# A change to a kernel

A Trainium2 kernel in raw Bass. Each change is traced through the code before it is run; then its result is given, and at the end why.

## The inputs

From the reference program:

~~~python
kernel_name = 'mk_conv_preact_d1_conv_nchw256_r4_00f009'
_drawn_inputs = setup_inputs
def setup_inputs(seed: int=0):
    np.random.seed(seed)
    _w = jnp.asarray
    def _rec_inputs():
        import jax
        import jax.numpy as jnp
        _gk = jax.random.key(seed)
        x = -0.0002091 + 1 * jax.random.normal(jax.random.fold_in(_gk, 1), (32, 64, 56, 56), jnp.float32)
        return x
    x = _rec_inputs()
    def _L0_conv_setup():
        import jax, jax.numpy as jnp
        import numpy as np
        BOUND = 1.0
        key = jax.random.key(seed)
        kx, kw = jax.random.split(key)
        x = jax.random.normal(kx, (32, 64, 56, 56), dtype=jnp.float32)
        fan_in = 64 * 3 * 3
        fan_out = 64 * 3 * 3
        std = 2.0 * np.sqrt(2.0 / (fan_in + fan_out))
        W = jax.random.normal(kw, (64, 64, 3, 3), dtype=jnp.float32) * std
        return {'x': x, 'W': W}
    _L0_conv_all = _L0_conv_setup()
    _L0_conv_in = {k: v for k, v in _L0_conv_all.items() if k in ('W',)}
    del _L0_conv_all
    return {'x': x, 'L0_conv_W': _L0_conv_in['W']}
def setup_inputs(seed=0):
    import zlib
    import numpy as np
    out = dict(_drawn_inputs(seed))
    spreads = {}
    factors = {}
    for name, (base, spread) in spreads.items():
        noise = np.random.default_rng([zlib.crc32(name.encode()), seed]).standard_normal(out[name].shape)
        drawn = base * np.exp(spread * noise) if base else spread * noise
        out[name] = jnp.asarray(drawn.astype(out[name].dtype))
    for name, factor in factors.items():
        out[name] = (out[name] * factor).astype(out[name].dtype)
    return out
~~~

## The kernel

This version passes the check below. Lines that stand in the diff are not repeated here, as marked.

~~~python
from contextlib import ExitStack
import concourse.bass as bass
from concourse import mybir
F32 = mybir.dt.float32
F16 = mybir.dt.float16
ALU = mybir.AluOpType
ACT = mybir.ActivationFunctionType
# ... lines 8 to 18 stand in the diff
    assert 2 * C == 128 and CO == C and C // GROUPS == 2 and KH == KW == 3
# ... lines 20 to 52 stand in the diff
        def sb(name, shape, dt):
            return ctx.enter_context(nc.sbuf_tensor(name, shape, dt))
# ... lines 55 to 81 stand in the diff
        ident_step = sem("ident_step")
# ... lines 83 to 443 stand in the diff
            pe.wait_ge(w_step, 2)
            for t in range(TAPS):
                for lanes in (LOW, HIGH):
                    mm = pe.matmul(psum[lanes, t // 8, (t % 8) * CO:(t % 8 + 1) * CO],
                                   w_sign[:, t, :], ident[:], start=True, stop=True)
# ... lines 449 to 487 stand in the diff
    import concourse.bacc as _bacc
    from concourse import mybir as _mybir
    from concourse.bass_utils import run_bass_kernel_spmd as _run
    nc = _bacc.Bacc("TRN2", target_bir_lowering=False, num_devices=1)
    arrays, args = {}, []
    for name in _INS:
        a = _np.ascontiguousarray(inputs[name])
        arrays[f"in_{name}_dram"] = a
        args.append(nc.dram_tensor(f"in_{name}_dram", a.shape, _mybir.dt.from_np(a.dtype), kind="ExternalInput").ap())
    shape = tuple(inputs["x"].shape)
    args.append(nc.dram_tensor("out_0_dram", shape, _mybir.dt.float32, kind="ExternalOutput").ap())
    conv_preact_kernel(nc, *args)
    r = _run(nc, [arrays], core_ids=[0])
    return r.results[0]["out_0_dram"]
~~~

## The check

Each version is built for the chip and then run in the instruction-level simulator with its race detector on. The run must end, and the outputs must be finite and agree with the reference within bounds. A version can fail by a data race, a semaphore race, a deadlock, NaN or inf, wrong values, a read of memory that it has not written, or a refusal by the build. The simulator fills memory that was never written with NaN and refuses most reads of bytes that still belong to an earlier tile.

## Change 1, to the kernel above

~~~diff
--- before.py
+++ after.py
@@ -8,11 +8,11 @@
 GROUPS = 32
 EPS = 1e-5
 SCALE = 2.0 ** 9
-XRING = 4
-ORING = 4
-TRING = 2
+XRING = 8
+HRING = 3
 NRING = 2
-WARM_UP = 25
+AHEAD = 5
+WARM_UP = 24
 def conv_preact_kernel(nc: bass.Bass, x: bass.AP, w: bass.AP, out: bass.AP):
     B, C, H, W = x.shape
     CO, _, KH, KW = w.shape
@@ -20,33 +20,21 @@
     assert (C // GROUPS) * H * W * SCALE ** 2 < 65504.0 ** 2
     PAIRS = B // 2
     HW = H * W
-    BR = 8
+    TAPS = KH * KW
+    BR = 7
     BN = BR * W
     NB = H // BR
-    TAPS = KH * KW
-    GR = [range(0, 2), range(2, 4), range(4, 6), range(6, 7)]
-    NG = len(GR)
-    PARTS = [range(0, 2), range(2, NG)]
-    NP = len(PARTS)
+    assert NB == 8 and BN <= 512
+    CUTS = [0, 15, 29, 43, 56]
+    CHUNKS = list(zip(CUTS[:-1], CUTS[1:]))
+    NC = len(CHUNKS)
+    SN = 8 * W
+    NS = HW // SN
+    PARTS = [range(0, 4), range(4, NS)]
     PARTS0 = [range(0, 2), range(2, 4), range(4, 5), range(5, 6), range(6, 7)]
-    def elements(blocks):
-        return slice(blocks[0] * BN, (blocks[-1] + 1) * BN)
-    def part_of(groups):
-        return slice(GR[groups[0]][0] * BN, (GR[groups[-1]][-1] + 1) * BN)
-    assert BN <= 512 and H % BR == 0 and GR[-1][-1] == PARTS0[-1][-1] == NB - 1
-    assert PAIRS % XRING == 0 and PAIRS > XRING and XRING % TRING == 0 and TRING == NRING
-    assert ORING == XRING
-    FIRST = [(0, 9), (9, 17), (17, 25), (25, 41), (41, 56)]
-    REST = [(0, 14), (14, 28), (28, 42), (42, 56)]
-    NF, NR = len(FIRST), len(REST)
-    POOL_B = [3, 2]
-    EARLY = [NF - 1, 2]
-    def chunks(first):
-        return FIRST if first else REST
-    def chunks_done(pair, c, first):
-        return c + 1 if first else (pair - 1) * NR + NF + c + 1
-    def chunk_of_row(row, first):
-        return next(c for c, (a, b) in enumerate(chunks(first)) if a <= row < b)
+    assert PAIRS % XRING == 0 and (PAIRS - 1) % HRING == 0
+    HI_OF_FIRST = 3
+    LO_OF_FIRST = 2
     x_pairs = x.rearrange("(n b) c h w -> n (b c) (h w)", b=2)
     out_pairs = out.rearrange("(n b) c h w -> n (b c) (h w)", b=2)
     with ExitStack() as ctx:
@@ -55,27 +43,26 @@
         def sem(name):
             return ctx.enter_context(nc.semaphore(name))
         xbuf = sb("xbuf", [128, XRING, HW], F32)
-        obuf = sb("obuf", [128, ORING, HW], F32)
         xnorm = sb("xnorm", [128, NRING, HW], F32)
-        halves = sb("halves", [128, TRING, 2, HW], F16)
+        his = sb("his", [128, HRING, HW], F16)
+        los = sb("los", [128, HRING, HW], F16)
+        moved = sb("moved", [128, 2, BN], F32)
         w_raw = sb("w_raw", [CO, C * TAPS], F32)
         w_pos = sb("w_pos", [CO, C * TAPS], F32)
         w_sign = sb("w_sign", [CO, TAPS, C], F16)
         w_taps = sb("w_taps", [128, TAPS, CO], F16)
         ident = sb("ident", [CO, CO], F16)
-        stats = sb("stats", [128, 2, NB, 6], F32)
-        own = sb("own", [128, 2], F32)
-        other = sb("other", [128, 2], F32)
-        half_mean, neg_mean, half_var, apart, within, var, std, inv, dev = [
-            sb(name, [128, 1], F32) for name in
-            ("half_mean", "neg_mean", "half_var", "apart", "within", "var", "std", "inv", "dev")]
+        stats = sb("stats", [128, 2, 2 * NS, 6], F32)
+        group = sb("group", [128, 2], F32)
+        var, std, inv, dev = [sb(name, [128, 1], F32) for name in ("var", "std", "inv", "dev")]
         coef = sb("coef", [128, XRING, 2], F32)
         zero = sb("zero", [128, 1], F32)
+        small = sb("small", [128, 1], F32)
         warm = sb("warm", [128, 1], F32)
         psum = ctx.enter_context(nc.psum_tensor("psum", [128, 8, 512], F32))
         x0_loaded = [sem(f"x0_loaded{h}") for h in range(len(PARTS0))]
-        loaded = [[sem(f"loaded{s}_{h}") for h in range(NP)] for s in range(XRING)]
-        stored = [[sem(f"stored{s}_{h}") for h in range(NP)] for s in range(ORING)]
+        loaded = [[sem(f"loaded{s}_{h}") for h in range(len(PARTS))] for s in range(XRING)]
+        stored = [[sem(f"stored{s}_{g}") for g in range(2)] for s in range(XRING)]
         last_stored = sem("last_stored")
         w_loaded = sem("w_loaded")
         w_step = sem("w_step")
@@ -83,361 +70,297 @@
         zero_ready = sem("zero_ready")
         w_turned = sem("w_turned")
         w_ready = sem("w_ready")
-        blocks_ready = sem("blocks_ready")
+        stats_ready = sem("stats_ready")
         coef_step = sem("coef_step")
-        var_ready = sem("var_ready")
+        group_ready = sem("group_ready")
         std_ready = sem("std_ready")
         coef_ready = sem("coef_ready")
-        xnorm_early = sem("xnorm_early")
+        xnorm_first = sem("xnorm_first")
         xnorm_ready = sem("xnorm_ready")
+        hi_first = sem("hi_first")
         hi_ready = sem("hi_ready")
-        hi_a_ready = sem("hi_a_ready")
-        lo_a_first = sem("lo_a_first")
-        lo_a_ready = sem("lo_a_ready")
-        lo_b_ready = sem("lo_b_ready")
+        lo_first = sem("lo_first")
+        lo_ready = sem("lo_ready")
         conv_done = sem("conv_done")
-        evacuated = sem("evacuated")
+        straight0 = sem("straight0")
+        evacuated1 = sem("evacuated1")
+        moved_ready = sem("moved_ready")
+        added = sem("added")
+        LOW, HIGH, ALL = slice(0, 64), slice(64, 128), slice(0, 128)
         def rows(t, a, b):
             return t[:, a * W:b * W].rearrange("p (h w) -> p h w", w=W)
-        def half_rows(img, slot, lanes, a, b):
-            return rows(halves[lanes, slot, img, :], a, b)
-        LOW, HIGH, ALL = slice(0, 64), slice(64, 128), slice(0, 128)
-        def loads_done(it, s):
-            return 16 * (it + 1) if s else 16 * it
-        def early_done(pair, c):
-            return sum(EARLY[:pair]) + c + 1
+        def xnorm_done(pair, c):
+            return c - 1 if pair == 0 else 2 + (pair - 1) * NC + c + 1
+        def hi_done(pair, c):
+            return max(c, 1) if pair == 0 else HI_OF_FIRST + (pair - 1) * NC + c + 1
+        def lo_done(pair, c):
+            return c - 1 if pair == 0 else LO_OF_FIRST + (pair - 1) * NC + c + 1
+        def x_blocks(lanes, s, g, odd):
+            half = xbuf[lanes, s, g * 4 * BN:(g + 1) * 4 * BN]
+            return half.rearrange("p (k o m) -> p k o m", k=2, o=2)[:, :, odd, :]
+        def psum_blocks(lanes, g, odd):
+            banks = psum[lanes, 4 * g:4 * g + 4, 0:BN]
+            return banks.rearrange("p (k o) m -> p k o m", o=2)[:, :, odd, :]
         block = ctx.enter_context(nc.Block())
         @block.sync
         def _(sp):
             sp.dma_start(w_raw[:], w.rearrange("o c h w -> o (c h w)")).then_inc(w_loaded, 16)
-            for h, blocks in enumerate(PARTS0):
-                part = elements(blocks)
+            for h, pieces in enumerate(PARTS0):
+                part = slice(pieces[0] * SN, (pieces[-1] + 1) * SN)
                 sp.dma_start(xbuf[:, 0, part], x_pairs[0][:, part]).then_inc(x0_loaded[h], 16)
-            for s in range(1, XRING):
-                for h, groups in enumerate(PARTS):
-                    part = part_of(groups)
-                    sp.dma_start(xbuf[:, s, part], x_pairs[s][:, part]).then_inc(loaded[s][h], 16)
-            def store(pair, s, groups, done):
-                sp.wait_ge(evacuated, pair * NG + groups[-1] + 1)
-                part = part_of(groups)
-                sp.dma_start(out_pairs[pair][:, part], obuf[:, s, part]).then_inc(done, 16)
-            def store_and_load(pair, it, s, first=False):
-                if not (first and s < 2):
-                    for h in range(NP):
-                        sp.wait_ge(stored[(s - 2) % ORING][h], 16 * (it + 1) if s >= 2 else 16 * it)
-                for h, groups in enumerate(PARTS):
-                    part = part_of(groups)
-                    sp.wait_ge(evacuated, pair * NG + groups[-1] + 1)
-                    sp.dma_start(xbuf[:, s, part], x_pairs[pair + XRING][:, part]).then_inc(loaded[s][h], 16)
-                    store(pair, s, groups, stored[s][h])
+            def load(pair):
+                s = pair % XRING
+                for h, pieces in enumerate(PARTS):
+                    part = slice(pieces[0] * SN, (pieces[-1] + 1) * SN)
+                    if pair >= XRING:
+                        for g in range(2):
+                            sp.wait_ge(stored[s][g], 16 * (pair // XRING))
+                    sp.dma_start(xbuf[:, s, part], x_pairs[pair][:, part]).then_inc(loaded[s][h], 16)
+            def store(pair, g):
+                s = pair % XRING
+                part = slice(g * 4 * BN, (g + 1) * 4 * BN)
+                if g == 0:
+                    sp.wait_ge(straight0, pair + 1)
+                    sp.wait_ge(added, pair + 1)
+                else:
+                    sp.wait_ge(evacuated1, 3 * (pair + 1))
+                sp.dma_start(out_pairs[pair][:, part], xbuf[:, s, part]).then_inc(stored[s][g], 16)
+            for pair in range(1, AHEAD):
+                load(pair)
+            for pair in range(PAIRS - 1):
+                if pair + AHEAD < PAIRS:
+                    load(pair + AHEAD)
+                store(pair, 0)
+                store(pair, 1)
+            last = PAIRS - 1
+            s = last % XRING
+            store(last, 0)
+            def out_blocks(lanes, odd):
+                half = out_pairs[last][lanes, 4 * BN:8 * BN]
+                return half.rearrange("p (k o m) -> p k o m", k=2, o=2)[:, :, odd, :]
+            sp.wait_ge(evacuated1, 3 * last + 1)
+            sp.dma_start(out_blocks(ALL, 0), x_blocks(ALL, s, 1, 0)).then_inc(last_stored, 16)
+            sp.wait_ge(evacuated1, 3 * last + 2)
+            sp.dma_start(out_blocks(LOW, 1), x_blocks(LOW, s, 1, 1)).then_inc(last_stored, 16)
+            sp.wait_ge(evacuated1, 3 * last + 3)
+            sp.dma_start(out_blocks(HIGH, 1), x_blocks(HIGH, s, 1, 1)).then_inc(last_stored, 16)
             for s in range(XRING):
-                store_and_load(s, 0, s, first=True)
-            with sp.Fori(1, PAIRS // XRING - 1) as it:
-                for s in range(XRING):
-                    store_and_load(it * XRING + s, it, s)
-            for s in range(XRING):
-                pair = PAIRS - XRING + s
+                sp.wait_ge(stored[s][0], 16 * (PAIRS // XRING))
                 if s < XRING - 1:
-                    for h, groups in enumerate(PARTS):
-                        store(pair, s, groups, stored[s][h])
-                else:
-                    for g in range(NG):
-                        store(pair, s, [g], last_stored)
-            sp.wait_ge(last_stored, 16 * NG)
-            for s in range(XRING):
-                for h in range(NP):
-                    pairs_stored = PAIRS // XRING - (s == XRING - 1)
-                    sp.wait_ge(stored[s][h], 16 * pairs_stored)
-        def lo_a_done(pair, c, first):
-            return chunks_done(pair, c, first) - 1
+                    sp.wait_ge(stored[s][1], 16 * (PAIRS // XRING))
+            sp.wait_ge(stored[XRING - 1][1], 16 * (PAIRS // XRING - 1))
+            sp.wait_ge(last_stored, 3 * 16)
         @block.gpsimd
         def _(pool):
             nc.gpsimd.memset(ident[:], 0.0).then_inc(ident_step, 1)
             pool.wait_ge(ident_step, 1)
             nc.gpsimd.affine_select(out=ident[:], in_=ident[:], compare_op=ALU.not_equal, fill=1.0,
                                     base=0, pattern=[[-1, CO]], channel_multiplier=1).then_inc(ident_step, 1)
-            def lo_a(pair, slot, c, first=False, early=False):
-                a, b = chunks(first)[c]
-                if early and c < EARLY[pair]:
-                    pool.wait_ge(xnorm_early, early_done(pair, c))
-                pool.wait_ge(hi_ready, chunks_done(pair, c, first))
-                nc.gpsimd.tensor_tensor(half_rows(0, slot, LOW, a, b), rows(xnorm[LOW, slot, :], a, b),
-                                        half_rows(1, slot, LOW, a, b), ALU.subtract).then_inc(lo_a_ready, 1)
-            def lo_b(pair, slot, c, first=False):
-                a, b = chunks(first)[c]
-                pool.wait_ge(lo_a_ready, lo_a_done(pair, c, first))
-                pool.wait_ge(lo_b_ready, chunks_done(pair, c - 1, first))
-                nc.gpsimd.tensor_tensor(half_rows(1, slot, LOW, a, b), rows(xnorm[HIGH, slot, :], a, b),
-                                        half_rows(1, slot, HIGH, a, b), ALU.subtract).then_inc(lo_b_ready, 1)
-            for c in range(1, NF):
-                lo_a(0, 0, c, first=True, early=True)
-                if c >= POOL_B[0]:
-                    lo_b(0, 0, c, first=True)
-            for c in range(NR):
-                lo_a(1, 1, c, early=True)
-                if c >= POOL_B[1]:
-                    lo_b(1, 1, c)
-            with pool.Fori(1, PAIRS // TRING) as it:
-                for s in range(TRING):
-                    for c in range(NR):
-                        lo_a(it * TRING + s, s, c)
+            def lo(pair, c):
+                a, b = CHUNKS[c]
+                pool.wait_ge(hi_ready, hi_done(pair, c))
+                nc.gpsimd.tensor_tensor(rows(los[:, pair % HRING, :], a, b), rows(xnorm[:, pair % NRING, :], a, b),
+                                        rows(his[:, pair % HRING, :], a, b), ALU.subtract).then_inc(lo_ready, 1)
+            def add(pair):
+                s = pair % XRING
+                pool.wait_ge(moved_ready, 2 * (pair + 1))
+                nc.gpsimd.tensor_tensor(x_blocks(ALL, s, 0, 1), moved[:], x_blocks(ALL, s, 0, 1),
+                                        ALU.add).then_inc(added, 1)
+            lo(0, 2)
+            lo(0, 3)
+            for pair in range(1, PAIRS):
+                lo(pair, 0)
+                lo(pair, 1)
+                add(pair - 1)
+                lo(pair, 2)
+                lo(pair, 3)
+            add(PAIRS - 1)
         @block.scalar
         def _(act):
             def deviation(pair):
-                act.wait_ge(var_ready, pair + 1)
-                nc.scalar.activation(std[:], var[:], ACT.Sqrt,
-                                     bias=zero[:]).then_inc(std_ready, 1)
-            def normalise(s, slot, a, b):
-                nc.scalar.activation(xnorm[:, slot, a * W:b * W], xbuf[:, s, a * W:b * W], ACT.Identity,
+                act.wait_ge(group_ready, pair + 1)
+                nc.scalar.activation(std[:], group[:, 1:2], ACT.Sqrt, bias=small[:],
+                                     scale=0.25 / SCALE ** 2).then_inc(std_ready, 1)
+            def normalise(pair, c):
+                a, b = CHUNKS[c]
+                s = pair % XRING
+                if pair >= NRING:
+                    act.wait_ge(lo_ready, lo_done(pair - NRING, NC - 1))
+                nc.scalar.activation(xnorm[:, pair % NRING, a * W:b * W], xbuf[:, s, a * W:b * W], ACT.Identity,
                                      bias=coef[:, s, 1:2], scale=coef[:, s, 0:1]).then_inc(xnorm_ready, 1)
-            def hi(slot, a, b):
-                nc.scalar.copy(half_rows(1, slot, ALL, a, b),
-                               rows(xnorm[:, slot, :], a, b)).then_inc(hi_ready, 1)
-            def hi_a(slot, a, b):
-                nc.scalar.copy(half_rows(0, slot, HIGH, a, b),
-                               rows(xnorm[LOW, slot, :], a, b)).then_inc(hi_a_ready, 1)
-            def hi_from_x(s, a, b):
-                nc.scalar.activation(half_rows(1, s, ALL, a, b), rows(xbuf[:, s, :], a, b), ACT.Identity,
-                                     bias=coef[:, s, 1:2], scale=coef[:, s, 0:1]).then_inc(hi_ready, 1)
-            def hi_a_from_x(s, a, b):
-                nc.scalar.activation(half_rows(0, s, HIGH, a, b), rows(xbuf[LOW, s, :], a, b), ACT.Identity,
-                                     bias=coef[LOW, s, 1:2], scale=coef[LOW, s, 0:1]).then_inc(hi_a_ready, 1)
-            def own_chunks_done(pair, c, first=False):
-                return chunks_done(pair, c, first) - (EARLY[0] if first else sum(EARLY))
-            act.wait_ge(zero_ready, 1)
+            def hi(pair, c):
+                a, b = CHUNKS[c]
+                if pair >= HRING:
+                    act.wait_ge(conv_done, 4 * (pair - HRING + 1))
+                act.wait_ge(xnorm_ready, xnorm_done(pair, c))
+                nc.scalar.copy(his[:, pair % HRING, a * W:b * W],
+                               xnorm[:, pair % NRING, a * W:b * W]).then_inc(hi_ready, 1)
+            def move(pair):
+                act.wait_ge(conv_done, 4 * pair + 2)
+                if pair >= 1:
+                    act.wait_ge(added, pair)
+                nc.scalar.mul(moved[LOW], psum_blocks(HIGH, 0, 1), 1.0 / SCALE).then_inc(moved_ready, 1)
+                nc.scalar.mul(moved[HIGH], psum_blocks(LOW, 0, 1), 1.0 / SCALE).then_inc(moved_ready, 1)
+            act.wait_ge(zero_ready, 2)
             nc.scalar.activation(warm[:], zero[:], ACT.Sqrt, bias=zero[:])
             act.wait_ge(w_turned, 1)
             nc.scalar.copy(w_taps[:, 0:8, :], psum[:, 0, :].rearrange("p (t o) -> p t o", o=CO)).then_inc(w_ready, 1)
             nc.scalar.copy(w_taps[:, 8, :], psum[:, 1, 0:CO]).then_inc(w_ready, 1)
             deviation(0)
             act.wait_ge(coef_ready, 2)
-            for c in range(EARLY[0]):
-                hi_from_x(0, *FIRST[c])
-                if c > 0:
-                    hi_a_from_x(0, *FIRST[c - 1])
-            normalise(0, 0, *FIRST[4])
-            hi_a_from_x(0, *FIRST[3])
-            act.wait_ge(xnorm_ready, own_chunks_done(0, 4, first=True))
-            hi(0, *FIRST[4])
-            hi_a(0, *FIRST[4])
+            a, b = CHUNKS[0]
+            nc.scalar.activation(his[:, 0, a * W:b * W], xbuf[:, 0, a * W:b * W], ACT.Identity,
+                                 bias=coef[:, 0, 1:2], scale=coef[:, 0, 0:1]).then_inc(hi_ready, 1)
+            normalise(0, 2)
+            normalise(0, 3)
+            hi(0, 2)
+            hi(0, 3)
             deviation(1)
-            act.wait_ge(coef_ready, 2 * 2)
-            hi_from_x(1, *REST[0])
-            normalise(1, 1, *REST[2])
-            hi_from_x(1, *REST[1])
-            hi_a_from_x(1, *REST[0])
-            act.wait_ge(xnorm_ready, own_chunks_done(1, 2))
-            hi(1, *REST[2])
-            hi_a_from_x(1, *REST[1])
-            normalise(1, 1, *REST[3])
-            hi_a(1, *REST[2])
-            act.wait_ge(xnorm_ready, own_chunks_done(1, 3))
-            hi(1, *REST[3])
-            hi_a(1, *REST[3])
-            def pair_after(pair, s, slot, back):
-                deviation(pair)
+            for pair in range(1, PAIRS):
                 act.wait_ge(coef_ready, 2 * (pair + 1))
-                act.wait_ge(lo_b_ready, back)
-                normalise(s, slot, *REST[0])
-                normalise(s, slot, *REST[1])
-                act.wait_ge(conv_done, (pair - TRING + 1) * NB)
-                for c in range(NR):
-                    act.wait_ge(xnorm_ready, own_chunks_done(pair, c))
-                    hi(slot, *REST[c])
-                    if c > 0:
-                        hi_a(slot, *REST[c - 1])
-                    if c + 2 < NR:
-                        normalise(s, slot, *REST[c + 2])
-                hi_a(slot, *REST[NR - 1])
-            pair_after(2, 2, 0, NF)
-            pair_after(3, 3, 1, chunks_done(1, NR - 1, False))
-            with act.Fori(1, PAIRS // XRING) as it:
-                for s in range(XRING):
-                    pair = it * XRING + s
-                    pair_after(pair, s, s % TRING, chunks_done(pair - NRING, NR - 1, False))
+                normalise(pair, 0)
+                normalise(pair, 1)
+                hi(pair, 0)
+                normalise(pair, 2)
+                hi(pair, 1)
+                move(pair - 1)
+                hi(pair, 2)
+                normalise(pair, 3)
+                if pair + 1 < PAIRS:
+                    deviation(pair + 1)
+                hi(pair, 3)
+            move(PAIRS - 1)
         @block.vector
         def _(dve):
             nc.vector.memset(zero[:], 0.0).then_inc(zero_ready, 1)
+            nc.vector.memset(small[:], EPS * 0.25 / SCALE ** 2).then_inc(zero_ready, 1)
             dve.wait_ge(w_loaded, 16)
             nc.vector.tensor_scalar(w_pos[:], w_raw[:], 0.0, -1.0, ALU.is_gt, ALU.add).then_inc(w_step, 1)
             dve.wait_ge(w_step, 1)
             nc.vector.scalar_tensor_tensor(w_sign[:], w_raw[:].rearrange("o (c t) -> o t c", t=TAPS), 0.0,
                                            w_pos[:].rearrange("o (c t) -> o t c", t=TAPS),
                                            ALU.is_ge, ALU.add).then_inc(w_step, 1)
-            def block_stats(s, blocks):
-                for n in blocks:
-                    nc.vector.bn_stats(stats[:, s % 2, n, :], xbuf[:, s, n * BN:(n + 1) * BN]).then_inc(blocks_ready, 1)
-            STEPS = 9
-            QUARTER = 0.25 / SCALE ** 2
-            def wait_blocks(pair):
-                dve.wait_ge(blocks_ready, (pair + 1) * NB)
-            def aggregate(s):
-                nc.vector.bn_aggr(own[:], stats[:, s % 2]).then_inc(coef_step, 1)
+            STEPS = 4
+            def piece_stats(pair, n):
+                s = pair % XRING
+                for h, pieces in enumerate(PARTS):
+                    if pair and n == pieces[0]:
+                        dve.wait_ge(loaded[s][h], 16 * (pair // XRING + (s > 0)))
+                nc.vector.bn_stats(stats[:, pair % 2, n, :], xbuf[:, s, n * SN:(n + 1) * SN]).then_inc(stats_ready, 1)
             def swap(pair):
+                dve.wait_ge(stats_ready, (pair + 1) * NS)
+                nc.vector.stream_shuffle(stats[:, pair % 2, NS:2 * NS, :], stats[:, pair % 2, 0:NS, :],
+                                         [i ^ 1 for i in range(32)]).then_inc(coef_step, 1)
+            def aggregate(pair):
                 dve.wait_ge(coef_step, pair * STEPS + 1)
-                nc.vector.tensor_scalar(half_mean[:], own[:, 0:1], -0.5, None, ALU.mult).then_inc(coef_step, 1)
-                nc.vector.stream_shuffle(other[:], own[:], [i ^ 1 for i in range(32)]).then_inc(coef_step, 1)
-                nc.vector.tensor_scalar(half_var[:], own[:, 1:2], 0.5 * QUARTER, EPS * QUARTER,
+                nc.vector.bn_aggr(group[:], stats[:, pair % 2]).then_inc(group_ready, 1)
+            def variance(pair):
+                dve.wait_ge(group_ready, pair + 1)
+                nc.vector.tensor_scalar(var[:], group[:, 1:2], 0.25 / SCALE ** 2, EPS * 0.25 / SCALE ** 2,
                                         ALU.mult, ALU.add).then_inc(coef_step, 1)
-            def combine(pair):
-                dve.wait_ge(coef_step, pair * STEPS + 4)
-                nc.vector.tensor_scalar(apart[:], own[:, 0:1], other[:, 0:1], 0.5 * QUARTER ** 0.5,
-                                        ALU.subtract, ALU.mult).then_inc(coef_step, 1)
-                nc.vector.tensor_scalar(within[:], other[:, 1:2], 0.5 * QUARTER, half_var[:],
-                                        ALU.mult, ALU.add).then_inc(coef_step, 1)
-                nc.vector.tensor_scalar(neg_mean[:], other[:, 0:1], -0.5, half_mean[:],
-                                        ALU.mult, ALU.add).then_inc(coef_step, 1)
-            def variance(pair):
-                dve.wait_ge(coef_step, pair * STEPS + 7)
-                nc.vector.tensor_scalar(var[:], apart[:], apart[:], within[:],
-                                        ALU.mult, ALU.add).then_inc(var_ready, 1)
             def inverse(pair):
                 dve.wait_ge(std_ready, pair + 1)
                 nc.vector.reciprocal(inv[:], std[:]).then_inc(coef_step, 1)
             def newton(pair):
-                dve.wait_ge(coef_step, pair * STEPS + 8)
+                dve.wait_ge(coef_step, pair * STEPS + 3)
                 nc.vector.tensor_scalar(dev[:], var[:], inv[:], std[:], ALU.mult, ALU.add).then_inc(coef_step, 1)
-            def scale(pair, s):
-                dve.wait_ge(coef_step, pair * STEPS + 9)
-                nc.vector.reciprocal(coef[:, s, 0:1], dev[:]).then_inc(coef_ready, 1)
-            def bias(pair, s):
+            def scale(pair):
+                dve.wait_ge(coef_step, pair * STEPS + 4)
+                nc.vector.reciprocal(coef[:, pair % XRING, 0:1], dev[:]).then_inc(coef_ready, 1)
+            def bias(pair):
                 dve.wait_ge(coef_ready, 2 * pair + 1)
-                nc.vector.tensor_scalar(coef[:, s, 1:2], neg_mean[:], coef[:, s, 0:1], None,
-                                        ALU.mult).then_inc(coef_ready, 1)
-            def normalise(s, c):
-                a, b = chunks(s == 0)[c]
-                dve.wait_ge(coef_ready, 2 * (s + 1))
-                nc.vector.tensor_scalar(xnorm[:, s, a * W:b * W], xbuf[:, s, a * W:b * W],
-                                        coef[:, s, 0:1], coef[:, s, 1:2],
-                                        ALU.mult, ALU.add).then_inc(xnorm_early, 1)
-            def lo_a_of_first():
-                a, b = FIRST[0]
-                dve.wait_ge(xnorm_early, 1)
-                dve.wait_ge(hi_ready, 1)
-                nc.vector.tensor_tensor(half_rows(0, 0, LOW, a, b), rows(xnorm[LOW, 0, :], a, b),
-                                        half_rows(1, 0, LOW, a, b), ALU.subtract).then_inc(lo_a_first, 1)
-            def lo_b(pair, slot, some, first=False):
-                a, b = chunks(first)[some[0]][0], chunks(first)[some[-1]][1]
-                dve.wait_ge(hi_ready, chunks_done(pair, some[-1], first))
-                if first and some[0] == 0:
-                    dve.wait_ge(lo_a_first, 1)
+                nc.vector.tensor_scalar(coef[:, pair % XRING, 1:2], group[:, 0:1], coef[:, pair % XRING, 0:1], -1.0,
+                                        ALU.mult, ALU.mult).then_inc(coef_ready, 1)
+            def normalise_first(c):
+                a, b = CHUNKS[c]
+                nc.vector.tensor_scalar(xnorm[:, 0, a * W:b * W], xbuf[:, 0, a * W:b * W],
+                                        coef[:, 0, 0:1], coef[:, 0, 1:2], ALU.mult, ALU.add).then_inc(xnorm_first, 1)
+            def hi_of_first(c):
+                a, b = CHUNKS[c]
+                nc.vector.tensor_scalar(his[:, 0, a * W:b * W], xbuf[:, 0, a * W:b * W],
+                                        coef[:, 0, 0:1], coef[:, 0, 1:2], ALU.mult, ALU.add).then_inc(hi_first, 1)
+            def lo_of_first(c):
+                a, b = CHUNKS[c]
+                dve.wait_ge(xnorm_first, c + 1)
+                if c == 0:
+                    dve.wait_ge(hi_ready, hi_done(0, 0))
                 else:
-                    dve.wait_ge(lo_a_ready, lo_a_done(pair, some[-1], first))
-                nc.vector.tensor_tensor(half_rows(1, slot, LOW, a, b), rows(xnorm[HIGH, slot, :], a, b),
-                                        half_rows(1, slot, HIGH, a, b), ALU.subtract).then_inc(lo_b_ready, len(some))
-            def evacuate(pair, s, g):
-                b0, n = GR[g][0], len(GR[g])
-                dve.wait_ge(conv_done, pair * NB + b0 + n)
-                x_part = xbuf[:, s, b0 * BN:(b0 + n) * BN].rearrange("p (n m) -> p n m", m=BN)
-                out_part = obuf[:, s, b0 * BN:(b0 + n) * BN].rearrange("p (n m) -> p n m", m=BN)
-                nc.vector.scalar_tensor_tensor(out_part, psum[:, b0:b0 + n, 0:BN], 1.0 / SCALE, x_part,
-                                               ALU.mult, ALU.add).then_inc(evacuated, 1)
-            def stats_of(it, s, blocks):
-                for n in blocks:
-                    for h, groups in enumerate(PARTS):
-                        if n == GR[groups[0]][0]:
-                            dve.wait_ge(loaded[s][h], loads_done(it, s))
-                    block_stats(s, [n])
-            for h, blocks in enumerate(PARTS0):
+                    dve.wait_ge(hi_first, 1)
+                nc.vector.tensor_tensor(rows(los[:, 0, :], a, b), rows(xnorm[:, 0, :], a, b),
+                                        rows(his[:, 0, :], a, b), ALU.subtract).then_inc(lo_first, 1)
+            def evacuate(pair, g, lanes, of, odd, done):
+                xs = x_blocks(lanes, pair % XRING, g, odd)
+                nc.vector.scalar_tensor_tensor(xs, psum_blocks(of, g, odd), 1.0 / SCALE, xs,
+                                               ALU.mult, ALU.add).then_inc(done, 1)
+            def evacuate0(pair):
+                dve.wait_ge(conv_done, 4 * pair + 2)
+                evacuate(pair, 0, ALL, ALL, 0, straight0)
+            def evacuate1(pair, k):
+                dve.wait_ge(conv_done, 4 * pair + 4)
+                lanes, of, odd = [(ALL, ALL, 0), (LOW, HIGH, 1), (HIGH, LOW, 1)][k]
+                evacuate(pair, 1, lanes, of, odd, evacuated1)
+            for h, pieces in enumerate(PARTS0):
                 dve.wait_ge(x0_loaded[h], 16)
-                block_stats(0, blocks)
-            wait_blocks(0)
+                for n in pieces:
+                    piece_stats(0, n)
+            swap(0)
             aggregate(0)
-            swap(0)
-            combine(0)
             variance(0)
             inverse(0)
             newton(0)
-            scale(0, 0)
-            bias(0, 0)
-            normalise(0, 0)
-            normalise(0, 1)
-            lo_a_of_first()
-            lo_b(0, 0, [0], first=True)
-            normalise(0, 2)
-            normalise(0, 3)
-            lo_b(0, 0, [1], first=True)
-            stats_of(0, 1, [0, 1])
-            lo_b(0, 0, [2], first=True)
-            stats_of(0, 1, [2, 3, 4, 5, 6])
-            wait_blocks(1)
+            scale(0)
+            bias(0)
+            dve.wait_ge(coef_ready, 2)
+            normalise_first(0)
+            hi_of_first(1)
+            normalise_first(1)
+            lo_of_first(0)
+            lo_of_first(1)
+            for n in range(NS):
+                piece_stats(1, n)
+            swap(1)
             aggregate(1)
-            swap(1)
-            combine(1)
+            piece_stats(2, 0)
             variance(1)
-            stats_of(0, 2, [0])
             inverse(1)
+            piece_stats(2, 1)
             newton(1)
-            stats_of(0, 2, [1])
-            scale(1, 1)
-            bias(1, 1)
-            for c in range(EARLY[1]):
-                normalise(1, c)
-            stats_of(0, 2, [2])
-            evacuate(0, 0, 0)
-            stats_of(0, 2, [3])
-            lo_b(1, 1, [0])
-            stats_of(0, 2, [4])
-            lo_b(1, 1, [1])
-            stats_of(0, 2, [5, 6])
-            wait_blocks(2)
-            aggregate(2)
-            evacuate(0, 0, 1)
-            swap(2)
-            combine(2)
-            variance(2)
-            stats_of(0, 3, [0])
-            inverse(2)
-            newton(2)
-            scale(2, 2)
-            bias(2, 2)
-            evacuate(0, 0, 2)
-            stats_of(0, 3, [1, 2])
-            evacuate(0, 0, 3)
-            stats_of(0, 3, [3, 4, 5, 6])
-            def pair_step(it, s, lo, coefs, blocks):
-                pair = it * XRING + s
-                slot1, slot2, slot3 = (s + 1) % TRING, (s + 2) % XRING, (s + 3) % XRING
-                turn3 = it + (s + 3) // XRING
-                def next_lo(c):
-                    if lo:
-                        lo_b(pair + 1, slot1, [c])
-                def after_next(step, *args):
-                    if coefs:
-                        step(*args)
-                def third(*some):
-                    if blocks:
-                        stats_of(turn3, slot3, some)
-                if not blocks:
-                    for h in range(NP):
-                        dve.wait_ge(stored[s][h], 16 * it)
-                after_next(wait_blocks, pair + 2)
-                evacuate(pair, s, 0)
-                after_next(aggregate, slot2)
-                next_lo(0)
-                after_next(swap, pair + 2)
-                third(0)
-                after_next(combine, pair + 2)
-                next_lo(1)
-                after_next(variance, pair + 2)
-                third(1)
-                evacuate(pair, s, 1)
-                after_next(inverse, pair + 2)
-                third(2)
-                after_next(newton, pair + 2)
-                next_lo(2)
-                after_next(scale, pair + 2, slot2)
-                next_lo(3)
-                after_next(bias, pair + 2, slot2)
-                evacuate(pair, s, 2)
-                third(3)
-                evacuate(pair, s, 3)
-                third(4, 5, 6)
-            with dve.Fori(0, PAIRS // XRING - 1) as it:
-                for p in range(1, XRING + 1):
-                    pair_step(it + p // XRING, p % XRING, True, True, True)
-            for s in range(1, XRING):
-                pair_step(PAIRS // XRING - 1, s, s + 1 < XRING, s + 2 < XRING, False)
+            scale(1)
+            bias(1)
+            evacuate0(0)
+            for n in range(2, NS):
+                piece_stats(2, n)
+            for pair in range(1, PAIRS):
+                nxt = pair + 1 < PAIRS
+                after = pair + 2 < PAIRS
+                if nxt:
+                    swap(pair + 1)
+                evacuate1(pair - 1, 0)
+                if nxt:
+                    aggregate(pair + 1)
+                evacuate1(pair - 1, 1)
+                if nxt:
+                    variance(pair + 1)
+                evacuate1(pair - 1, 2)
+                if after:
+                    piece_stats(pair + 2, 0)
+                if nxt:
+                    inverse(pair + 1)
+                if after:
+                    piece_stats(pair + 2, 1)
+                if nxt:
+                    newton(pair + 1)
+                    scale(pair + 1)
+                    bias(pair + 1)
+                if after:
+                    for n in range(2, 5):
+                        piece_stats(pair + 2, n)
+                evacuate0(pair)
+                if after:
+                    for n in range(5, NS):
+                        piece_stats(pair + 2, n)
+            for k in range(3):
+                evacuate1(PAIRS - 1, k)
         @block.tensor
         def _(pe):
             pe.wait_ge(ident_step, 2)
@@ -449,39 +372,58 @@
             mm.then_inc(w_turned, 1)
             pe.wait_ge(w_ready, 2)
             for _ in range(WARM_UP):
-                for cols in (LOW, HIGH):
-                    pe.matmul(psum[cols, 7, 0:7 * CO], w_taps[:, 0, :],
-                              w_taps[:, 0:7, :].rearrange("p t o -> p (t o)"), start=True, stop=True)
-            ORDER = sorted(range(TAPS), key=lambda t: (abs(t // KW - 1), abs(t % KW - 1)))
-            def convolve(pair, slot, first=False, banks_used=True):
-                for n in range(NB):
-                    last_row = min((n + 1) * BR, H - 1)
-                    c = chunk_of_row(last_row, first)
-                    if n == 0 or c != chunk_of_row(min(n * BR, H - 1), first):
-                        pe.wait_ge(hi_a_ready, chunks_done(pair, c, first))
-                        if first and c == 0:
-                            pe.wait_ge(lo_a_first, 1)
+                for lanes, cols, bank in ((LOW, LOW, 4), (LOW, HIGH, 5), (HIGH, LOW, 6), (HIGH, HIGH, 7)):
+                    pe.matmul(psum[cols, bank, 0:BN], w_taps[lanes, 0, :],
+                              w_taps[lanes, 0:7, 0:56].rearrange("p t o -> p t o"), start=True, stop=True)
+            ORDER = sorted(range(TAPS), key=lambda t: (abs(t // KW - 1) + abs(t % KW - 1), t))
+            def products(slot, half, g, k, t, start, stop):
+                dy, dx = t // KW - 1, t % KW - 1
+                left, right = max(0, -dx), min(W, W - dx)
+                first = 4 * g + 2 * k
+                other = 4 * g + 2 - 2 * k
+                for lanes, cols, n in ((LOW, LOW, first), (HIGH, HIGH, other),
+                                       (LOW, HIGH, first + 1), (HIGH, LOW, other + 1)):
+                    a, b = max(n * BR, -dy), min((n + 1) * BR, H - dy)
+                    outs = psum[cols, n, 0:BN].rearrange("p (h w) -> p h w", w=W)
+                    mm = pe.matmul(outs[:, a - n * BR:b - n * BR, left:right], w_taps[lanes, t, :],
+                                   rows(half[lanes, slot, :], a + dy, b + dy)[:, :, left + dx:right + dx],
+                                   start=start, stop=stop)
+                return mm
+            def phase(slot, g, k):
+                for i, t in enumerate(ORDER):
+                    products(slot, his, g, k, t, i == 0, False)
+            def phase_lo(slot, g, k):
+                for i, t in enumerate(reversed(ORDER)):
+                    mm = products(slot, los, g, k, t, False, i == TAPS - 1)
+                mm.then_inc(conv_done, 1)
+            for g in range(2):
+                if g == 0:
+                    pe.wait_ge(hi_ready, hi_done(0, 0))
+                    pe.wait_ge(hi_first, 1)
+                else:
+                    pe.wait_ge(hi_ready, hi_done(0, 3))
+                for k in range(2):
+                    phase(0, g, k)
+                    if k == 0 and g == 0:
+                        pe.wait_ge(lo_first, 2)
+                    elif k == 0:
+                        pe.wait_ge(lo_ready, lo_done(0, 3))
+                    phase_lo(0, g, k)
+            with pe.Fori(0, (PAIRS - 1) // HRING) as it:
+                for j in range(HRING):
+                    pair = it * HRING + (1 + j)
+                    for g in range(2):
+                        pe.wait_ge(hi_ready, pair * NC + (HI_OF_FIRST - NC + 2 * g + 2))
+                        if g == 0:
+                            pe.wait_ge(straight0, pair)
+                            pe.wait_ge(moved_ready, pair * 2)
                         else:
-                            pe.wait_ge(lo_a_ready, lo_a_done(pair, c, first))
-                        pe.wait_ge(lo_b_ready, chunks_done(pair, c, first))
-                    if banks_used and n in [g[0] for g in GR]:
-                        g = [g[0] for g in GR].index(n)
-                        pe.wait_ge(evacuated, (pair - 1) * NG + g + 1)
-                    for k, t in enumerate(ORDER):
-                        dy, dx = t // KW - 1, t % KW - 1
-                        a, b = max(n * BR, -dy), min((n + 1) * BR, H - dy)
-                        left, right = max(0, -dx), min(W, W - dx)
-                        for img, cols in enumerate((LOW, HIGH)):
-                            outs = psum[cols, n, 0:BN].rearrange("p (h w) -> p h w", w=W)
-                            mm = pe.matmul(outs[:, a - n * BR:b - n * BR, left:right], w_taps[:, t, :],
-                                           half_rows(img, slot, ALL, a + dy, b + dy)[:, :, left + dx:right + dx],
-                                           start=(k == 0), stop=(k == TAPS - 1))
-                    mm.then_inc(conv_done, 1)
-            convolve(0, 0, first=True, banks_used=False)
-            convolve(1, 1)
-            with pe.Fori(1, PAIRS // TRING) as it:
-                for s in range(TRING):
-                    convolve(it * TRING + s, s)
+                            pe.wait_ge(evacuated1, pair * 3)
+                        for k in range(2):
+                            phase((1 + j) % HRING, g, k)
+                            if k == 0:
+                                pe.wait_ge(lo_ready, pair * NC + (LO_OF_FIRST - NC + 2 * g + 2))
+                            phase_lo((1 + j) % HRING, g, k)
 _INS = ["x", "L0_conv_W"]
 def kernel(**inputs):
     import numpy as _np
~~~

### Trace

1. The diff, hunk by hunk.
- Constants: XRING=8, HRING=3, NRING=2, AHEAD=5, WARM_UP=24.
- Geometry: BR=7, BN=392, NB=8; CHUNKS (0,15),(15,29),(29,43),(43,56); SN=448, NS=7; PARTS and PARTS0 now count stats pieces.
- Buffers: `obuf` and `halves` go; `his`, `los`, `moved`, `group`, `small` come; `stats` doubles; results are added into `xbuf` in place.
- Semaphores: `straight0`, `evacuated1`, `moved_ready`, `added`, `hi_first`, `lo_first`, `xnorm_first`, `group_ready`, `stats_ready`, `stored[s][g]`.
- All five engine programs are rewritten. TensorE now uses K=64 row tiles and column tiles.

2. Space per partition: xbuf 100352, xnorm 25088, his and los 37632, moved 3136, w_raw and w_pos 4608, w_sign and w_taps 2304, ident 128, stats 672, plus small ones. That is about 174 KB against roughly 208 KiB. PSUM is 8 banks. Both fit.

3. Asserts: PAIRS=16, 16%8=0, 15%3=0, NB=8, 392<=512. All hold.

4. Which PSUM bytes does `products` fill? For g=0,k=0: image 0 to bank 0 LOW, image 1 to bank 2 HIGH, image 0 to bank 1 HIGH, image 1 to bank 3 LOW. For k=1: bank 2 LOW, bank 0 HIGH, bank 3 HIGH, bank 1 LOW. Even banks are therefore straight and odd banks hold the images crossed. `evacuate0` reads even banks ALL to ALL; `move` copies HIGH to `moved[LOW]` and back; `evacuate1` uses (LOW, HIGH, 1) and (HIGH, LOW, 1). The crossing is undone everywhere.

5. Accumulation: ORDER[0] is the centre tap, full 7x56, with `start` on `i == 0`. The `los` pass runs reversed and ends with the centre tap and `stop`. The Trainium skill's PSUM page says a start clears bits of one bank over the written quadrants only, so k=1's start on bank 2 LOW leaves bank 2 HIGH alone. No two open groups share a bank and quadrant.

6. Could row tiles collide? At the k=0 to k=1 turn, (HIGH,HIGH,bank 2) is followed closely by (LOW,LOW,bank 2): two row tiles in one bank but different quadrants. The same page quotes a vendor warning by bank, while its measured error is for one bank x quadrant. The written halves are disjoint, so no shared bytes; some risk stays. Warm-up uses banks 4 to 7, one per tile.

7. Warm-up operand shape: output `[64, 392]`, moving `[64,7,56]` (the rearrange is an identity). Both have 392 elements per partition. Whether the builder wants equal ranks is not shown; it remains a small build risk. Old bytes in banks 0 and 1 are read by ScalarE before `w_ready` 2.

8. Coverage: group 0 covers rows 0..27 and reads up to row 28, inside chunks 0 and 1 (rows below 29). Loop waits: `pair*4 + 1` equals hi_done(pair,1)=3+4(pair-1)+2, and `pair*4+3` equals hi_done(pair,3). For lo: `pair*4` and `pair*4+2` equal lo_done(pair,1) and (pair,3). Pair 0: hi_ready 1 and 3, hi_first 1, lo_first 2, lo_ready 2, all incremented that many times. Slots (1+j)%3 equal pair%3.

9. PSUM reuse: pair p's group 0 waits `straight0` >= p and `moved_ready` >= 2p; group 1 waits `evacuated1` >= 3p. These cover every reader of the earlier pair. VectorE reads banks 0 and 2 while ScalarE reads 1 and 3 and TensorE is in 4 to 7. No bank is shared.

10. In-place `xbuf`: does evacuation overwrite elements that ScalarE still normalises? Group 0 writes rows 0..27 after conv_done 4p+2, which follows hi and lo of chunks 0 and 1, hence their normalise reads. Chunk 2 starts at row 29. Statistics of the pair precede its coefficients. Pool's `add` writes odd blocks, VectorE even blocks, disjoint. `store(pair,0)` waits both `straight0` and `added`.

11. `moved`: `move(pair)` waits `added` >= pair, so add(pair-1) has read it. The add waits 2(pair+1).

12. xnorm slot 0 at pair 2: `lo_ready` >= 2 covers only chunks 2 and 3 of pair 0; chunks 0 and 1 are read by VectorE in `lo_of_first`. Does anything cover those? normalise(2,0) follows `coef_ready` 6, from bias(2), which VectorE issues after evacuate0(0), which waited conv_done 2, which needs lo_first 2. Ordered through semaphores.

13. his and los reuse: `hi` waits conv_done 4(pair-2), the end of pair-3. Pool's lo waits that hi, so `los` is covered too.

14. Coefficients: STEPS=4 are swap, variance, inverse, newton, and the waits +1, +3, +4 match. std is half the scaled deviation; var*inv+std doubles it, so coef = SCALE/deviation. `group` for pair+1 is written after inverse(pair) saw `std_ready`, so deviation(pair) has read it; bias(pair) reads it earlier on VectorE, where an instruction starts after the previous pipeline drains. `std` is rewritten only after group_ready for the next pair, later than newton. stats slot pair%2 is rewritten after aggregate(pair), whose `group_ready` variance waited. Swapping partition pairs and aggregating 14 rows gives the two-channel statistics.

15. Loads: pairs 8..15 wait both stored halves at 16; `loaded` is 16 for slot 0 at pair 8 and 32 for the others, matching `pair // XRING + (s > 0)`. End waits: stored[s][0] 32, stored[s][1] 32 except slot 7 at 16, last_stored 48. All match.

16. Deadlock for a middle trip: VectorE's inverse(p+1) waits ScalarE's deviation(p+1), which follows move(p-1) and hi(p,2). Those need conv_done 4(p-1)+2, lo of p-2, and coef of p from the previous trip. aggregate(p+1) precedes inverse and needs evacuate1(p-1,0), conv_done 4p, met by hi(p-1,3) and lo(p-1,3) of ScalarE's and Pool's earlier trip. Pool's lo(p,0) and lo(p,1) follow hi(p,0) and hi(p,1), issued before move(p-1); add(p-1) follows that move. SP's load(p+5) waits a store three pairs back. No cycle. Last trip: VectorE skips p+1 work, move(15) and add(15) follow, and evacuate1(15,k) closes.

17. Legality: in `evacuate1` k=1 the PSUM input starts at 64 and the SBUF input at 0. The VectorE page's quadrant rule concerns two SBUF inputs, and only one is here. Pool touches SBUF only. `small` is covered by `zero_ready` 2.

18. Weighing: no wait was found short. The riskiest new access is the in-place write of xbuf beside the chunked reads, closed by the conv_done chain and the chunk cut at row 29. Residual doubts are the warm-up operand ranks and the row tiles sharing a bank. The forecast is a pass.

Verdict before the run: it passes the check (chance of passing: 80 in 100).

### Result

The version failed with a data race.

~~~text
PsumBankConflict: PSUM bank conflict (core 0): PE WRITE(psum) and the earlier PE WRITE(psum) both use PSUM bank 6, partitions 0-31, and nothing orders them: the earlier instruction is PE instruction #113 and engine PE is only synchronized with PE instructions through #18. PSUM collision: two Tensor Engine matmuls from different row tiles (stationary operands at SBUF partitions 64 and 0, tiling mode 64x64) write the same PSUM bank quadrant (partitions 0-63 and 0-63) without ordering. The PE array runs different row tiles of one tiling mode concurrently; on trn2 this is NRT error 1004 (PSUM_COLLISION) at 4 or more fp32 columns per matmul and silently wrong sums at 1-2 columns.
Prior Instruction I-1431 :  PE Matmult out=[dt.float32@psum_set+3072:[[4096, 64], [1, 392]]] in=[dt.float16@w_taps_set+36864:[[576, 64], [64, 7], [1, 56]], dt.float16@w_taps_set+36864:[[576, 64], [1, 64]]] start_tensor_calc=True stop_tensor_calc=True tile_size=(64, 64) tile_position=(64, 0) 
Current Instruction I-1654 :  PE Matmult out=[dt.float32@psum_set+3072:[[4096, 64], [1, 392]]] in=[dt.float16@his_set+2352:[[9408, 64], [1, 392]], dt.float16@w_taps_set+256:[[576, 64], [1, 64]]] start_tensor_calc=True stop_tensor_calc=False tile_size=(64, 64) tile_position=(0, 0) 
~~~

## Trying a fix

The message sets PE #113 against a later write to bank 6, both on partitions 0-63. After 18 transposes, #113 is the third matmul of the last warm-up round: `(HIGH, LOW, 6)`, row tile 64. The later one reads `his` at 2352 = 42*56, so it is the first product of g=1, k=1: `(LOW, LOW, first)` with first = 6, row tile 0. PE's synchronisation through #18 covers only the transposes. The new warm-up tuple is at fault; step 6 weighed row tiles only between convolution products. `(HIGH, HIGH, 7)` has the same slip against `(LOW, HIGH, first + 1)`, bank 7. In one tiling mode, each bank quadrant needs one row tile, or a wait or an explicit drain between the two. The convolution always writes 6 HIGH and 7 LOW from row tile 64, so exchanging the two bank numbers suffices without a new semaphore.

~~~diff
--- before.py
+++ after.py
@@ -373,5 +373,5 @@
             pe.wait_ge(w_ready, 2)
             for _ in range(WARM_UP):
-                for lanes, cols, bank in ((LOW, LOW, 4), (LOW, HIGH, 5), (HIGH, LOW, 6), (HIGH, HIGH, 7)):
+                for lanes, cols, bank in ((LOW, LOW, 4), (LOW, HIGH, 5), (HIGH, LOW, 7), (HIGH, HIGH, 6)):
                     pe.matmul(psum[cols, bank, 0:BN], w_taps[lanes, 0, :],
                               w_taps[lanes, 0:7, 0:56].rearrange("p t o -> p t o"), start=True, stop=True)
~~~

Warm-up then writes 4 LOW and 5 HIGH from row tile 0, and 7 LOW and 6 HIGH from row tile 64, as `products` does in every pair. The message's quadrant scope leaves the other halves of those banks free. Matmul counts, waits and space stay the same. The remaining risk is a fault hidden later in the run, such as in the crossed evacuation or the slot reuse; the recounted waits there hold, so a pass is likely. Chance of passing: 84 in 100.

The patched version passed the check.

The pass confirms that one row tile per bank half ends the report. The exchanged entries for banks 6 and 7 ran together, so the run does not prove either alone; the patched version was not run on a chip. The patch cures the fault for the check, adds no wait and gives up nothing of the change. A wait between warm-up and convolution is another way.

## Why change 1 failed

The message and the Trainium skill's PSUM page give the rule: different row tiles of one tiling mode may not write one bank quadrant unordered. Before the change, warm-up and convolution used all 128 rows, `w_taps[:, 0, :]` and `w_taps[:, t, :]`, so there was one row tile. In this program 217 matmuls lie between the pair, against a 64-deep queue, and matmuls complete in program order (TensorE page).

On a chip. Only the checker objects to this; by the code and the pages no harm to the result on a chip follows (not run).

The trace in hindsight. Step 6 came closest, but closed the warm-up with "Warm-up uses banks 4 to 7, one per tile". So it did weigh row tiles beyond the convolution products, contrary to what the try says, but it compares warm-up entries with each other, not with the convolution's later owner of each bank half. Step 7 checked the warm-up's shapes and the transposes' banks 0 and 1, not which row tile later writes banks 4 to 7.

Step 4's own table, shifted by four banks and joined with the `lanes` column of `products`, would have shown it: banks 4 and 5 match the warm-up, banks 6 and 7 do not.

Step 14's appeal to pipeline drain was also loose: the skill's VectorE page says that a next instruction which is not held starts earlier. The passing run shows no failure there.

To carry over. When matmuls are split into row tiles, list for each PSUM bank and quadrant which row tile writes it across all phases, warm-up included. A change of owner between row tiles of one tiling mode needs a wait, direct or through a chain of waits, that reaches the earlier matmul's completion, or an explicit drain on TensorE between the two.
